# A change to a kernel

A Trainium2 kernel in Tile for eight cores. Each change is traced through the code before it is run; then its result is given, and at the end why.

## The inputs

From the reference program:

~~~python
kernel_name = 'mk_recurrent_d1_jaxref_r8_319757'
~~~

The reference program's inputs, by name, type and shape, before any split over the cores:

~~~text
L0_attn_x: bfloat16 [16, 256, 128]
L0_attn_W_re0: bfloat16 [128, 64]
L0_attn_b_re0: bfloat16 [64]
L0_attn_W_im0: bfloat16 [128, 64]
L0_attn_b_im0: bfloat16 [64]
L0_attn_W_re1: bfloat16 [128, 64]
L0_attn_b_re1: bfloat16 [64]
L0_attn_W_im1: bfloat16 [128, 64]
L0_attn_b_im1: bfloat16 [64]
L0_attn_W_gate: bfloat16 [128, 128]
L0_attn_b_gate: bfloat16 [128]
L0_ffn_Wg: bfloat16 [128, 8]
L0_ffn_bg: bfloat16 [8]
L0_ffn_W1: bfloat16 [8, 128, 512]
L0_ffn_W2: bfloat16 [8, 512, 128]
L0_ffn_W3: bfloat16 [8, 128, 512]
~~~

## The kernel

This version passes the check below.

~~~python
import ml_dtypes
import numpy as np
from concourse import bass, dve_ops, mybir
from concourse.libnrt import (
    PhysicalAddress,
    get_dma_mask_from_physical,
    logical_to_physical_core_id,
)
AF = mybir.ActivationFunctionType
OP = mybir.AluOpType
AX = mybir.AxisListType
BF = mybir.dt.bfloat16
F16 = mybir.dt.float16
F32 = mybir.dt.float32
I32 = mybir.dt.int32
U16 = mybir.dt.uint16
ET = mybir.EngineType
E, D, H = 8, 128, 512
CAP = 256
BIG = 3.38e38
RND16 = 1.5 * 2.0 ** 27
R_SC = (0.999, 0.9)
TH_SC = (0.01, 1.0)
PADC = 264
GRP = ((0, 2), (2, 4), (4, 6), (6, 8))
def input_shard_spec():
    return {"L0_attn_x": (("core_a", "core_b", "hbm"), None, None)}
def _scan_consts():
    p = np.arange(128)
    out = np.zeros((128, 4, 3, 128))
    for s in range(2):
        r, th = R_SC[s], TH_SC[s]
        for i, d in enumerate((-1, 0, 1)):
            k = 2 * (p[None, :] - p[:, None]) + d
            mag = np.where(k >= 0, 0.5 * (1 - r) * r ** np.maximum(k, 0), 0.0)
            out[:, 2 * s, i] = mag * np.cos(th * k)
            out[:, 2 * s + 1, i] = -mag * np.sin(th * k)
    return out.reshape(128, -1).astype(ml_dtypes.bfloat16)
def kernel(tc, ins, outs):
    nc = tc.nc
    out = outs[0]
    P = "L0_attn_"
    x = ins[P + "x"]
    tt_d = nc.inline_tensor(_scan_consts(), name="k_scan")
    pe, act, dve, pool, sp = nc.tensor, nc.scalar, nc.vector, nc.gpsimd, nc.sync
    with (
        tc.sbuf_pool(name="sb", bufs=1) as sb,
        tc.sbuf_pool(name="wk", bufs=5) as wk,
        tc.psum_pool(name="psa", bufs=2) as psA,
        tc.psum_pool(name="psb", bufs=3) as psB,
        tc.psum_pool(name="psy", bufs=1) as psY,
        tc.psum_pool(name="psx", bufs=1) as psX,
    ):
        x_sb = sb.tile([128, 4, 128], BF, name="x_sb")
        recv = [sb.tile([128, 8, 256], BF, name=f"recv{h}") for h in range(2)]
        ctx = tc.manual_schedule(engines={ET.PE, ET.Activation, ET.DVE, ET.Pool})
        ctx.__enter__()
        zero = sb.tile([128, 512], BF, name="zero")
        dve.memset(zero[:], 0.0)
        dif_i = sb.tile([128, 128], I32, name="dif_i")
        pool.iota(dif_i[:], [[1, 128]], base=0, channel_multiplier=-1)
        tie = sb.tile([128, 4, E], I32, name="tie")
        pool.iota(tie[:], [[0, 4], [-1, E]], base=7, channel_multiplier=0)
        e2_i = sb.tile([128, 4, E], I32, name="e2_i")
        pool.iota(e2_i[:], [[0, 4], [2, E]], base=0, channel_multiplier=0)
        eb_i = sb.tile([128, 16], I32, name="eb_i")
        pool.iota(eb_i[:], [[0, 2], [256, E]], base=0, channel_multiplier=0)
        val_i = sb.tile([128, 8], I32, name="val_i")
        pool.iota(val_i[:], [[256, 2], [0, 2], [128, 2]], base=0, channel_multiplier=1)
        it_i = sb.tile([128, 128], I32, name="it_i")
        pool.iota(it_i[:], [[0, 8], [1, 16]], base=0, channel_multiplier=0)
        col_i = sb.tile([128, 128], I32, name="col_i")
        pool.iota(col_i[:], [[16, 128]], base=0, channel_multiplier=0)
        blk_i = sb.tile([128, 8], I32, name="blk_i")
        pool.iota(blk_i[:], [[-16, 8]], base=0, channel_multiplier=1)
        eye = sb.tile([128, 128], BF, name="eye")
        dve.tensor_scalar(eye[:], dif_i[:], 0.0, None, OP.is_equal)
        cen = sb.tile([128, 128], BF, name="cen")
        dve.tensor_scalar(cen[:], dif_i[:], 0.0, 1.0 / 128, OP.is_equal, OP.subtract)
        low = sb.tile([128, 128], BF, name="low")
        dve.tensor_scalar(low[:], dif_i[:], 0.0, None, OP.is_gt)
        one = sb.tile([128, 128], BF, name="one")
        dve.memset(one[:], 1.0)
        eb = sb.tile([128, 4 * E], BF, name="eb")
        dve.tensor_copy(eb[:], e2_i[:].rearrange("p a b -> p (a b)"))
        m75 = sb.tile([128, 4 * E], BF, name="m75")
        dve.memset(m75[:], -7.5 / 128)
        eb75 = sb.tile([128, 16], F32, name="eb75")
        dve.tensor_scalar(eb75[:], eb_i[:], 7.5, None, OP.subtract)
        val = sb.tile([128, 8], F32, name="val")
        dve.tensor_copy(val[:], val_i[:])
        it16 = sb.tile([128, 128], F16, name="it16")
        dve.tensor_scalar(it16[:], it_i[:], 7.5, None, OP.subtract)
        col16 = sb.tile([128, 128], F16, name="col16")
        dve.tensor_copy(col16[:], col_i[:])
        blk_f = sb.tile([128, 8], I32, name="blk_f")
        dve.tensor_scalar(blk_f[:], blk_i[:], 4, None, OP.arith_shift_right)
        sel_i = sb.tile([128, 128], I32, name="sel_i")
        dve.tensor_scalar(sel_i[:], dif_i[:], 15, None, OP.bitwise_and)
        blk = sb.tile([128, 8], F32, name="blk")
        dve.tensor_scalar(blk[:], blk_f[:], 0.0, None, OP.is_equal)
        sel = sb.tile([128, 128], F16, name="sel")
        dve.tensor_scalar(sel[:], sel_i[:], 0.0, None, OP.is_equal)
        eye, cen, low, one = eye[:], cen[:], low[:], one[:]
        it16, col16 = it16[:], col16[:]
        with tc.collective(
            replica_groups=[list(range(8))], shared_outs=[r[:] for r in recv], sems=2
        ) as cc:
            sp.dma_start(
                out=x_sb[:].rearrange("p (b c) d -> p b (c d)", c=2),
                in_=x.rearrange("b (p c) d -> p b (c d)", c=2),
            )
            act.preload_act_table_set("sqrt_and_others")
            wg = sb.tile([128, E], BF, name="wg")
            act.dma_start(out=wg[:], in_=ins["L0_ffn_Wg"][:, :])
            bg = sb.tile([128, E], BF, name="bg")
            act.dma_start(out=bg[:], in_=ins["L0_ffn_bg"][:].partition_broadcast(128))
            wb = sb.tile([128, 4, 64], BF, name="wb")
            bb = sb.tile([128, 4, 64], BF, name="bb")
            pool.memset(bb[:], 0.0)
            names = ("re0", "im0", "re1", "im1")
            for i, nm in enumerate(names):
                pool.dma_start(out=wb[:, i, :], in_=ins[P + "W_" + nm][:, :])
            w1 = sb.tile([128, E, H], BF, name="w1")
            w3 = sb.tile([128, E, H], BF, name="w3")
            w2 = sb.tile([128, E, 4, D], BF, name="w2")
            W1, W3 = (ins["L0_ffn_" + k].rearrange("e d h -> d e h") for k in ("W1", "W3"))
            W2 = ins["L0_ffn_W2"].rearrange("e (p j) d -> p e j d", j=4)
            tt = sb.tile([128, 4, 384], BF, name="tt")
            wgate = sb.tile([128, 128], BF, name="wgate")
            bgate = sb.tile([128, 128], BF, name="bgate")
            pool.memset(bgate[:], 0.0)
            def load_w(lo, hi):
                sl = slice(lo, hi)
                sp.dma_start(out=w1[:, sl], in_=W1[:, sl])
                sp.dma_start(out=w3[:, sl], in_=W3[:, sl])
                sp.dma_start(out=w2[:, sl], in_=W2[:, sl])
            load_w(0, 1)
            load_w(1, 2)
            load_w(2, 4)
            for i, nm in enumerate(names):
                sp.dma_start(out=bb[0:1, i, :], in_=ins[P + "b_" + nm][:].unsqueeze(0))
            load_w(4, 6)
            load_w(6, 8)
            sp.dma_start(out=tt[:].rearrange("p a b -> p (a b)"), in_=tt_d[:, :])
            sp.dma_start(out=wgate[:], in_=ins[P + "W_gate"][:, :])
            sp.dma_start(out=bgate[0:1], in_=ins[P + "b_gate"][:].unsqueeze(0))
            rpe = [pe.shape_register(i) for i in range(16)]
            ract = [[act.shape_register(2 * (i % 8) + k) for k in range(2)] for i in range(16)]
            ryo = [[act.shape_register(16 + 2 * (i % 8) + k) for k in range(2)] for i in range(16)]
            rdve = [[dve.shape_register(2 * i + k) for k in range(2)] for i in range(16)]
            kpe = [pe.to_reg(1)]
            kact = [act.to_reg(v) for v in (1, 2, CAP, PADC, 0)]
            kdve = [dve.to_reg(v) for v in (1, 2, CAP, PADC)]
            why = "counts of at most 256 tokens and their prefix sums, by construction"
            def load(row, eng, mx, mn):
                return nc.values_load_multi_w_load_instructions(
                    row[0:1, :], engines=(eng,), min_val=mn, max_val=mx,
                    skip_runtime_bounds_check_because=why)[1]
            def shapes(eng, regs, k, cnt, lo_, hi_):
                for i in range(lo_, hi_, 2):
                    eng.move_shape(regs[i] + regs[i + 1],
                                   [[(k[0], cnt[j]), (s, k[1]), (k[0], k[0]), (k[0], k[0])]
                                    for j in (i, i + 1) for s in k[2:4]])
            def shapes_y(lo_, hi_):
                k = kact
                for i in range(lo_, hi_, 2):
                    act.move_shape(ryo[i] + ryo[i + 1],
                                   [[(k[0], nact[j]), (st_, k[1]), (k[0], k[0]), (k[0], k[0])]
                                    for j in (i, i + 1) for st_ in (k[4], oact[j])])
            eps = sb.tile([128, 1], F32, name="eps")
            dve.memset(eps[:], 1e-5)
            idx = [sb.tile([128, 4, 34], U16, name=f"idx{b}") for b in range(2)]
            idy = [sb.tile([128, 34], U16, name=f"idy{b}") for b in range(2)]
            yall = [sb.tile([128, 1024], BF, name=f"yall{b}") for b in range(2)]
            y_ps = [psY.tile([128, 512], F32, name=f"y_ps{k}") for k in range(2)]
            def warm(n_):
                for k in range(n_):
                    pe.matmul(y_ps[k % 2][:], zero[:, 0:128], zero[:])
            warm(4)
            rst = sb.tile([128, 2, E], F32, name="rst")
            pool.memset(rst[:], 1.0)
            pool.memset(rst[:, :, 0:1], 0.0)
            for b in range(2):
                pool.memset(idx[b][:, :, 32:34], 0)
                pool.memset(idy[b][:, 32:34], 0)
            pool.memset(yall[0][:], 0.0)
            ps_xt = psB.tile([128, 512], BF, name="ps_xt", tag="B")
            for c in range(4):
                pe.transpose(ps_xt[:, c * 128:(c + 1) * 128], x_sb[:, c, :], eye)
            ps_wg = psB.tile([128, E], F32, name="ps_wg", tag="B")
            pe.matmul(ps_wg[:], cen, wg[:])
            xt = sb.tile([128, 512], BF, name="xt")
            warm(2)
            for i in range(2):
                act.copy(xt[:, i * 256:(i + 1) * 256], ps_xt[:, i * 256:(i + 1) * 256])
            st = sb.tile([128, 4, 6], F32, name="st")
            mv = sb.tile([128, 4, 2], F32, name="mv")
            wghl = sb.tile([128, 2, E], BF, name="wghl")
            for c in range(3):
                dve.bn_stats(st[:, c, :], x_sb[:, c, :])
            dve.tensor_copy(wghl[:, 0, :], ps_wg[:])
            dve.bn_stats(st[:, 3, :], x_sb[:, 3, :])
            dve.tensor_tensor(wghl[:, 1, :], ps_wg[:], wghl[:, 0, :], OP.subtract)
            for c in range(4):
                dve.bn_aggr(mv[:, c, :], st[:, c, :])
            ps_l = psB.tile([128, 4, E], F32, name="ps_l", tag="B")
            for c in range(4):
                for k in range(2):
                    pe.matmul(ps_l[:, c, :], xt[:, c * 128:(c + 1) * 128], wghl[:, k, :],
                              start=(k == 0), stop=(k == 1))
            sd = sb.tile([128, 4, 1], F32, name="sd")
            act.activation(sd[:], mv[:, :, 1:2], AF.Sqrt, bias=eps[:])
            act.preload_act_table_set("silu_and_others")
            rstd = sb.tile([128, 4, 1], F32, name="rstd")
            dve.reciprocal(rstd[:], sd[:])
            nmr = sb.tile([128, 2], F32, name="nmr")
            xn = sb.tile([128, 4, 128], BF, name="xn")
            for c in range(2):
                pool.tensor_scalar(xn[:, c, :], x_sb[:, c, :], mv[:, c, 0:1], rstd[:, c, :],
                                   OP.subtract, OP.mult)
            l0 = sb.tile([128, 4, E], F32, name="l0")
            dve.tensor_tensor(l0[:], ps_l[:], rstd[:].to_broadcast([128, 4, E]), OP.mult)
            dve.scalar_tensor_tensor(nmr[:], mv[:, 2:4, 0], -1.0, rstd[:, 2:4, 0], OP.mult, OP.mult)
            for c in range(2, 4):
                act.activation(xn[:, c, :], x_sb[:, c, :], AF.Identity, bias=nmr[:, c - 2:c - 1],
                               scale=rstd[:, c, :])
            l1 = sb.tile([128, 4, E], F32, name="l1")
            dve.tensor_tensor(l1[:], l0[:], bg[:].unsqueeze(1).to_broadcast([128, 4, E]), OP.add)
            lg = sb.tile([128, 4, E], F32, name="lg")
            dve.scalar_tensor_tensor(lg[:].bitcast(I32), l1[:].bitcast(I32), -8, tie[:],
                                     OP.bitwise_and, OP.bitwise_or)
            m8 = sb.tile([128, 4, 8], F32, name="m8")
            for c in range(4):
                dve.max(m8[:, c, :], lg[:, c, :])
            mk = sb.tile([128, 4, E], BF, name="mk")
            dve.tensor_tensor(mk[:], lg[:], m8[:, :, 1:2].to_broadcast([128, 4, E]), OP.is_ge)
            ps_r = psB.tile([128, 4, E], F32, name="ps_r", tag="B")
            warm(5)
            pe.matmul(ps_r[:].rearrange("p c e -> p (c e)"), one, eb[:], start=True, stop=False)
            pe.matmul(ps_r[:].rearrange("p c e -> p (c e)"), one, m75[:], start=False, stop=False)
            pe.matmul(ps_r[:].rearrange("p c e -> p (c e)"), low,
                      mk[:].rearrange("p c e -> p (c e)"), start=False, stop=False)
            mk4 = mk[:].rearrange("p (b c) e -> p b c e", c=2)
            pe.matmul(ps_r[:].rearrange("p (b c) e -> p b c e", c=2)[:, :, 1, :], one,
                      mk4[:, :, 0, :], start=False, stop=True)
            ps_c = psB.tile([128, 2, E], F32, name="ps_c", tag="B")
            for c in range(2):
                pe.matmul(ps_c[:], one, mk4[:, :, c, :], start=(c == 0), stop=(c == 1))
            warm(1)
            dm = sb.tile([128, 4], F32, name="dm")
            dve.tensor_tensor(dm[:], m8[:, :, 0], m8[:, :, 1], OP.subtract)
            th = sb.tile([128, 4], F32, name="th")
            act.activation(th[:], dm[:], AF.Tanh, scale=0.5)
            oh = sb.tile([128, 2, 4, E], BF, name="oh")
            dve.tensor_tensor(
                oh[:], lg[:].unsqueeze(1).to_broadcast([128, 2, 4, E]),
                m8[:, :, 0:2].rearrange("p q k -> p k q").unsqueeze(3).to_broadcast([128, 2, 4, E]),
                OP.is_equal)
            pr = sb.tile([128, 2, 4, E], F32, name="pr")
            dve.tensor_tensor(pr[:], oh[:], ps_r[:].unsqueeze(1).to_broadcast([128, 2, 4, E]), OP.mult)
            nrow = sb.tile([1, 16], U16, name="nrow")
            dve.tensor_scalar(nrow[:], ps_c[0:1].rearrange("p b e -> p (b e)"), 1.0, None, OP.max)
            pos = sb.tile([128, 8], F32, name="pos")
            dve.tensor_reduce(pos[:], pr[:].rearrange("p k q e -> p (k q) e"), AX.X, OP.add)
            wt = sb.tile([128, 2, 4], F32, name="wt")
            dve.tensor_scalar(wt[:, 0, :], th[:], 0.5, 0.5, OP.mult, OP.add)
            hi = sb.tile([128, 8], F32, name="hi")
            dve.tensor_scalar(hi[:], pos[:], RND16, RND16, OP.add, OP.subtract)
            dve.tensor_scalar(wt[:, 1, :], th[:], -0.5, 0.5, OP.mult, OP.add)
            lo = sb.tile([128, 8], F32, name="lo")
            dve.tensor_tensor(lo[:], pos[:], hi[:], OP.subtract)
            av = sb.tile([128, 8, 128], F16, name="av")
            ob = sb.tile([128, 8, 128], F16, name="ob")
            obc = sb.tile([128, 2, 2, 32], F16, name="obc")
            xw = sb.tile([128, 2, 4, 128], BF, name="xw")
            xwt = [sb.tile([128, 512], BF, name=f"xwt{b}") for b in range(2)]
            xs = [[sb.tile([128, 516], BF, name=f"xs{b}{g}") for g in range(4)] for b in range(2)]
            def weigh(b, eng, c, k):
                q = 2 * b + c
                if eng is act:
                    act.activation(xw[:, k, q, :], xn[:, q, :], AF.Copy, scale=wt[:, k, q:q + 1])
                else:
                    eng.tensor_scalar(xw[:, k, q, :], xn[:, q, :], wt[:, k, q:q + 1], None, OP.mult)
            def weigh_t(b, pool_=psX, tag="X"):
                ps = pool_.tile([128, 2, 2, 128], BF, name="ps_xw", tag=tag)
                for c in range(2):
                    for k in range(2):
                        pe.transpose(ps[:, k, c, :], xw[:, k, 2 * b + c, :], eye)
                return ps
            KC = ((0, 0), (0, 1), (1, 0), (1, 1))
            def kq(b, k, c):
                return k * 4 + 2 * b + c
            def put(b, lo_, hi_, ps):
                dve.tensor_copy(idx[b][:, lo_:hi_, 0:32], ps[:].rearrange("p (g w) -> p g w", w=32))
            def index_a(b, sel_=KC):
                for k, c in sel_:
                    q = kq(b, k, c)
                    dve.tensor_scalar(av[:, q, :], it16, lo[:, q:q + 1], None, OP.is_equal)
            def index_b(b, lo_, hi_, sel_=KC):
                cs_ = slice(lo_ * 32, hi_ * 32)
                for k, c in sel_:
                    q = kq(b, k, c)
                    dve.tensor_scalar(ob[:, q, cs_], col16[:, cs_], hi[:, q:q + 1], val[:, q:q + 1],
                                      OP.is_equal, OP.mult)
            def index_m(b, lo_, hi_):
                ps = psX.tile([128, (hi_ - lo_) * 32], F32, name="ps_i", tag="X")
                cs_ = slice(lo_ * 32, hi_ * 32)
                for n_, (k, c) in enumerate(KC):
                    q = kq(b, k, c)
                    pe.matmul(ps[:], av[:, q, :], ob[:, q, cs_], start=(n_ == 0), stop=(n_ == 3))
                return ps
            def gather(b, lo_, hi_):
                for g in range(lo_, hi_):
                    pool.indirect_copy(xs[b][g][:], xwt[b][:], idx[b][:, g, 0:33], True)
            obq = obc[:].rearrange("p k c w -> p (k c) w")
            q0 = lambda t: t[:].rearrange("p (k b c) -> p k b c", k=2, b=2)[:, :, 0, :]
            dve.tensor_tensor(obc[:], col16[:, 0:32].unsqueeze(1).unsqueeze(1).to_broadcast([128, 2, 2, 32]),
                              q0(hi).unsqueeze(3).to_broadcast([128, 2, 2, 32]), OP.is_equal)
            weigh(0, pool, 0, 1)
            weigh(0, act, 0, 0)
            weigh(0, act, 1, 0)
            weigh(0, act, 1, 1)
            weigh(1, pool, 0, 0)
            weigh(1, pool, 0, 1)
            index_a(0)
            dve.tensor_tensor(obc[:], obc[:], q0(val).unsqueeze(3).to_broadcast([128, 2, 2, 32]), OP.mult)
            ndve = load(nrow, ET.DVE, CAP, 1)
            shapes(dve, rdve, kdve, ndve, 0, 4)
            ps_xn = psB.tile([128, 512], BF, name="ps_xn", tag="B")
            for c in range(4):
                pe.transpose(ps_xn[:, c * 128:(c + 1) * 128], xn[:, c, :], eye)
            xnt = sb.tile([128, 512], BF, name="xnt")
            warm(1)
            ps_xw0 = weigh_t(0, psA, "A")
            xv = lambda b, k: xwt[b][:].rearrange("p (k c) -> p k c", k=2)[:, k, :]
            act.copy(xv(0, 0), ps_xw0[:, 0].rearrange("p c w -> p (c w)"))
            ps_i0 = psB.tile([128, 32], F32, name="ps_i", tag="B")
            for n_, (k, c) in enumerate(KC):
                pe.matmul(ps_i0[:], av[:, kq(0, k, c), :], obq[:, n_, :], start=(n_ == 0), stop=(n_ == 3))
            put(0, 0, 1, ps_i0)
            dve.tensor_copy(xv(0, 1), ps_xw0[:, 1].rearrange("p c w -> p (c w)"))
            gather(0, 0, 1)
            weigh(1, act, 1, 0)
            weigh(1, act, 1, 1)
            npe = load(nrow, ET.PE, CAP, 1)
            for i in range(0, 16, 4):
                pe.move_shape(rpe[i:i + 4], [[(kpe[0], npe[j])] + [(kpe[0], kpe[0])] * 3 for j in range(i, i + 4)])
            nact = load(nrow, ET.Activation, CAP, 1)
            shapes(act, ract, kact, nact, 0, 4)
            act.copy(xnt[:], ps_xn[:])
            index_b(0, 1, 4)
            bt = sb.tile([128, 4, 256], BF, name="bt")
            ps_bt = {}
            def bt_mm(i, cc_):
                if cc_ == 0:
                    ps_bt[i] = psX.tile([128, 2, 256], F32, name="ps_b", tag="X")
                c = 2 * i + cc_
                pe.matmul(ps_bt[i][:, cc_, :], xnt[:, c * 128:(c + 1) * 128],
                          wb[:].rearrange("p a b -> p (a b)"), start=True, stop=False)
                pe.matmul(ps_bt[i][:, cc_, :], one, bb[:].rearrange("p a b -> p (a b)"),
                          start=False, stop=True)
            def bt_cp(i):
                act.copy(bt[:, 2 * i:2 * i + 2], ps_bt[i][:])
            h2 = sb.tile([128, 2, 256], BF, name="h2")
            ps_h = {}
            htok = sb.tile([128, 512], BF, name="htok")
            def conv(c_out, s):
                if c_out == 0 and s == 0:
                    ps_h[0] = psX.tile([128, 2, 2, 128], F32, name="ps_h", tag="X")
                btv = bt[:].rearrange("p (b c) w -> p b c w", c=2)
                n_ = 0
                for ri in range(2):
                    k = 2 * s + ri
                    for c in range(2):
                        blk_ = 1 - c + c_out
                        pe.matmul(ps_h[0][:, :, c_out, s * 64:(s + 1) * 64],
                                  tt[:, k, blk_ * 128:(blk_ + 1) * 128],
                                  btv[:, :, c, k * 64:(k + 1) * 64],
                                  start=(n_ == 0), stop=(n_ == 3))
                        n_ += 1
            def conv2():
                act.copy(htok[:], ps_h[0][:].rearrange("p b c d -> p (b c d)"))
            def h_t():
                ps_h[1] = psX.tile([128, 512], BF, name="ps_t", tag="X")
                for q in range(4):
                    pe.transpose(ps_h[1][:, q * 128:(q + 1) * 128], htok[:, q * 128:(q + 1) * 128], eye)
            def h_cp():
                act.copy(h2[:].rearrange("p b w -> p (b w)"), ps_h[1][:])
            hbg = sb.tile([128, 128], BF, name="hbg")
            tg = sb.tile([128, 2, 256], BF, name="tg")
            s_g = sb.tile([128, 2, 2, 128], BF, name="s_g")
            ps_g = {}
            def gate(b):
                if b == 0:
                    ps_g[0] = psX.tile([128, 4, 128], F32, name="ps_g", tag="X")
                for q in (2 * b, 2 * b + 1):
                    pe.matmul(ps_g[0][:, q, :], h2[:, q // 2, (q % 2) * 128:(q % 2 + 1) * 128], wgate[:],
                              start=True, stop=False)
                    pe.matmul(ps_g[0][:, q, :], one, hbg[:], start=False, stop=True)
            def gate_a():
                act.activation(tg[:].rearrange("p b w -> p (b w)"), ps_g[0][:].rearrange("p q d -> p (q d)"), AF.Tanh)
            ps_s = {}
            def gate_s(b):
                dve.scalar_tensor_tensor(s_g[:, b].rearrange("p c d -> p (c d)"), tg[:, b, :], 1.0,
                                         htok[:, b * 256:(b + 1) * 256], OP.add, OP.mult)
            dif = sb.tile([128, 2, 2, E], F32, name="dif")
            dsel = sb.tile([128, 2, 4, E], F32, name="dsel")
            dps = sb.tile([128, 8], F32, name="dps")
            cps = sb.tile([128, 8], F32, name="cps")
            cbk = sb.tile([128, 8, 8], F16, name="cbk")
            def compact(step):
                if step == -1:
                    dve.tensor_scalar(hbg[:], bgate[:], 0.5, None, OP.mult)
                elif step == 0:
                    be = lambda t: t.rearrange("p (b o e) -> p b o e", b=2, o=1).to_broadcast([128, 2, 2, E])
                    pool.tensor_tensor(dif[:], be(off[:]), be(eb75[:]), OP.subtract)
                elif step == 1:
                    pool.tensor_tensor(dsel[:], oh[:],
                                      dif[:].rearrange("p b c e -> p (b c) e").unsqueeze(1).to_broadcast([128, 2, 4, E]),
                                      OP.mult)
                elif step == 2:
                    d3 = dsel[:].rearrange("p k q e -> p (k q) e")
                    for w_ in (4, 2):
                        pool.tensor_tensor(d3[:, :, 0:w_], d3[:, :, 0:w_], d3[:, :, w_:2 * w_], OP.add)
                    pool.tensor_tensor(dps[:].unsqueeze(2), d3[:, :, 0:1], d3[:, :, 1:2], OP.add)
                elif step == 3:
                    pool.tensor_tensor(cps[:], dps[:], pos[:], OP.add)
                elif step == 4:
                    pool.tensor_tensor(cbk[:], cps[:].unsqueeze(2).to_broadcast([128, 8, 8]),
                                      blk[:].unsqueeze(1).to_broadcast([128, 8, 8]), OP.mult)
                elif step == 5:
                    ps_j = ps_s["j"] = psB.tile([128, 2, 2, 16], F32, name="ps_j", tag="B")
                    pe.matmul(ps_j[:].rearrange("p k b c -> p (k b c)"), sel[:],
                              cbk[:].rearrange("p q w -> p (q w)"))
                else:
                    ps_j = ps_s["j"]
                    for b in range(2):
                        dve.tensor_copy(idy[b][:, 0:32].rearrange("p (k c) -> p k c", k=2), ps_j[:, :, b, :])
            inc = sb.tile([128, 16], F32, name="inc")
            off = sb.tile([128, 16], F32, name="off")
            orow = sb.tile([1, 16], U16, name="orow")
            def offsets():
                dve.tensor_tensor_scan(inc[:], rst[:].rearrange("p b e -> p (b e)"),
                                       ps_c[:].rearrange("p b e -> p (b e)"), 0.0, OP.mult, OP.add)
                dve.tensor_tensor(off[:], inc[:], ps_c[:].rearrange("p b e -> p (b e)"), OP.subtract)
                dve.tensor_scalar(orow[:], off[0:1, :], float(CAP), None, OP.add)
            units = [(b, e) for b in range(2) for e in range(E)]
            hid = {}
            def up(i, jp):
                b, e = units[i]
                g = e // 2
                xe = xs[b][g][:, (e - GRP[g][0]) * CAP:(e - GRP[g][0] + 1) * CAP].shape_from_register(rpe[i])
                pa = psA.tile([128, 2, CAP], F32, name="pa", tag="A")
                pb = psB.tile([128, 2, CAP], F32, name="pb", tag="B")
                for w, pt in ((w1, pa), (w3, pb)):
                    we = w[:, e, :].rearrange("d (p j) -> d j p", j=4)
                    for jj in range(2):
                        pe.matmul(pt[:, jj, :].shape_from_register(rpe[i]), we[:, 2 * jp + jj, :], xe)
                sa = wk.tile([128, 2, PADC], BF, name="sa")
                act.activation(sa[:, :, 0:CAP].shape_from_register(ract[i][1]),
                               pa[:].shape_from_register(ract[i][0]), AF.Silu)
                hd = wk.tile([128, 2, PADC], BF, name="hd")
                dve.custom_op(dve_ops.TENSOR_MUL_SAT,
                              out=hd[:, :, 0:CAP].shape_from_register(rdve[i][1]),
                              in0=pb[:].shape_from_register(rdve[i][0]),
                              in1=sa[:, :, 0:CAP].shape_from_register(rdve[i][1]),
                              s0=BIG, s1=-BIG)
                hid[i, jp] = hd
            def down(i, jp):
                b, e = units[i]
                hd = hid.pop((i, jp))
                yp = y_ps[i % 2][:, 0:CAP]
                for jj in range(2):
                    j = 2 * jp + jj
                    pe.matmul(yp.shape_from_register(rpe[i]), w2[:, e, j, :],
                              hd[:, jj, 0:CAP].shape_from_register(rpe[i]),
                              start=(j == 0), stop=(j == 3))
                if jp == 1:
                    ready.append(i)
            ready = []
            def evac():
                while ready:
                    i = ready.pop(0)
                    act.activation(yall[units[i][0]][:].shape_from_register(ryo[i][1]),
                                   y_ps[i % 2][:].unsqueeze(1).to_broadcast([128, 2, 512]).shape_from_register(ryo[i][0]), AF.Copy)
            ygs, accs, sgs = {}, {}, {}
            def fin_gather(h):
                yg = ygs[h] = sb.tile([128, 516], BF, name=f"yg{h}")
                pool.indirect_copy(yg[:], yall[h][:, CAP:CAP + 512], idy[h][:, 0:33], True)
            def fin_acc(h):
                yg = ygs[h]
                acc = accs[h] = psB.tile([128, 2, 128], F32, name="acc", tag="B")
                pe.matmul(acc[:], eye, xn[:, 2 * h:2 * h + 2, :], start=True, stop=False)
                for c in range(2):
                    for k in range(2):
                        o = k * 256 + c * 128
                        pe.matmul(acc[:, c, :], yg[:, o:o + 128], eye, start=False, stop=(c + k == 2))
            def fin_silu(h):
                g = sgs[h] = wk.tile([128, 2, 128], BF, name="g")
                act.activation(g[:], accs[h][:], AF.Silu)
            def fin_send(h):
                g = sgs[h]
                sg = wk.tile([128, 2, 128], BF, name="sg")
                dve.tensor_tensor(sg[:], g[:], s_g[:, h], OP.mult)
                mine = sb.tile([128, 256], BF, name=f"mine{h}")
                dve.tensor_tensor(mine[:].rearrange("p (c d) -> p c d", c=2), sg[:],
                                  x_sb[:, 2 * h:2 * h + 2, :], OP.add)
                rows = out[:, :, :].rearrange("(r h) (p c) d -> h p r (c d)", h=2, c=2)[h]
                for arm in tc.SwitchCoreId([ET.Pool, ET.SP], n=256):
                    me = arm.logical % 8
                    base = arm.logical - me
                    ph = int(arm) % 128
                    if me == 0:
                        tot = 0
                        for r in range(1, 8):
                            src = logical_to_physical_core_id(base + r, arm.node_id_4, trn_type="TRN2")
                            tot += bin(get_dma_mask_from_physical(src, ph)).count("1")
                        cc.wait_entry_barrier(synchronizes=[recv[h][:]])
                        cc.wait_inc(cc.sems[h], tot, acquire=[recv[h][:]])
                        sp.dma_start(out=rows[:, 0, :], in_=mine[:])
                        sp.dma_start(out=rows[:, 1:, :], in_=recv[h][:, 1:, :])
                    else:
                        dst = logical_to_physical_core_id(base, arm.node_id_4, trn_type="TRN2")
                        pa = PhysicalAddress.from_phys(dst, node_id=arm.node_id_4)
                        cc.remote_dma(recv[h][:, me, :], mine[:], remote_sem=cc.sems[h],
                                      pid=pa.pnc, routing_id=pa.rid,
                                      dma_engine_mask=get_dma_mask_from_physical(ph, dst))
            tmp = {}
            def sh(eng, i):
                shapes(*((act, ract, kact, nact) if eng is act else (dve, rdve, kdve, ndve)), i, i + 4)
            def xw1_t():
                tmp["xw1"] = weigh_t(1, psB, "B")
            def xw1_cp():
                act.copy(xwt[1][:], tmp["xw1"][:].rearrange("p k c w -> p (k c w)"))
            def idx_m():
                tmp["i1"] = index_m(1, 0, 4)
            def idx_put():
                put(1, 0, 4, tmp["i1"])
                gather(1, 0, 1)
                for st_ in range(5):
                    compact(st_)
                gather(1, 1, 4)
            pre = {
                1: lambda: xw1_cp(),
                3: lambda: sh(dve, 4),
                4: lambda: sh(act, 4),
                5: lambda: shapes_y(4, 8),
                9: lambda: (idx_put(), sh(dve, 8)),
                10: lambda: sh(act, 8),
                12: lambda: bt_cp(0),
                13: lambda: shapes_y(8, 12),
                14: lambda: sh(dve, 12),
                15: lambda: bt_cp(1),
                16: lambda: sh(act, 12),
                18: lambda: compact(6),
                21: lambda: shapes_y(12, 16),
                20: lambda: conv2(),
                22: lambda: (h_cp(), compact(-1)),
                25: lambda: gate_a(),
                26: lambda: gate_s(0),
                27: lambda: (fin_silu(0), gate_s(1)),
                28: lambda: fin_send(0),
            }
            post = {
                0: lambda: index_a(1, KC[2:3]),
                1: lambda: index_a(1, KC[3:]),
                2: lambda: index_b(1, 0, 4, KC[:1]),
                3: lambda: index_b(1, 0, 4, KC[1:2]),
                4: lambda: index_b(1, 0, 4, KC[2:3]),
                5: lambda: index_b(1, 0, 4, KC[3:]),
                8: lambda: idx_m(),
                10: lambda: bt_mm(0, 0),
                11: lambda: bt_mm(0, 1),
                13: lambda: bt_mm(1, 0),
                14: lambda: bt_mm(1, 1),
                15: lambda: conv(0, 0),
                16: lambda: (conv(0, 1), compact(5)),
                17: lambda: conv(1, 0),
                18: lambda: conv(1, 1),
                20: lambda: (h_t(), fin_gather(0)),
                23: lambda: gate(0),
                24: lambda: gate(1),
                25: lambda: fin_acc(0),
            }
            warm(2)
            xw1_t()
            tmp["i0"] = index_m(0, 1, 4)
            index_a(1, KC[:2])
            put(0, 1, 4, tmp["i0"])
            offsets()
            gather(0, 1, 4)
            halves = [(i, jp) for i in range(len(units)) for jp in range(2)]
            LAG = 3
            for t in range(len(halves) + LAG):
                if t < len(halves):
                    i, jp = halves[t]
                    pre.get(t, lambda: None)()
                    up(i, jp)
                    post.get(t, lambda: None)()
                if t == 2:
                    oact = load(orow, ET.Activation, 768, 256)
                    shapes_y(0, 4)
                evac()
                if t >= LAG:
                    down(*halves[t - LAG])
            evac()
            fin_gather(1)
            fin_acc(1)
            fin_silu(1)
            fin_send(1)
            ctx.__exit__(None, None, None)
~~~

## The check

Each version is built for the chip and then run in the instruction-level simulator with its race detector on. The run must end, and the outputs must be finite and agree with the reference within bounds. A version can fail by a data race, a semaphore race, a deadlock, NaN or inf, wrong values, a read of memory that it has not written, or a refusal by the build. The simulator fills memory that was never written with NaN and refuses most reads of bytes that still belong to an earlier tile. Tile gives a tile its slot at its first write; tiles of one tag take their slots in the order in which the code first writes them, while other ready work may be reordered; a deadlock over slots is found when the kernel is built. The race detector takes semaphore waits and drains, with what follows from them, as order. Queue order serves between TensorE's matmuls and transposes, except in the row-tile case below; on another engine it does not order a compute instruction's write after an earlier compute instruction's read, whatever the distance. It also counts as data races, when nothing orders them, two engines on one PSUM bank and 32-partition quadrant, reads included; two matmuls from different row tiles of one tiling mode into one bank and quadrant; and two Pool instructions in which different Q7 cores both read or both write the same 16 partitions, the cores being counted from each operand's start partition. A wait on an engine's compute instruction covers its earlier compute instructions. Most reads of SBUF or PSUM bytes last written under another tensor's name are refused, padding included.

## Change 1, to the kernel above

~~~diff
--- before.py
+++ after.py
@@ -47,9 +47,9 @@
         tc.sbuf_pool(name="sb", bufs=1) as sb,
         tc.sbuf_pool(name="wk", bufs=5) as wk,
         tc.psum_pool(name="psa", bufs=2) as psA,
-        tc.psum_pool(name="psb", bufs=3) as psB,
+        tc.psum_pool(name="psb", bufs=2) as psB,
         tc.psum_pool(name="psy", bufs=1) as psY,
-        tc.psum_pool(name="psx", bufs=1) as psX,
+        tc.psum_pool(name="psx", bufs=2) as psX,
     ):
         x_sb = sb.tile([128, 4, 128], BF, name="x_sb")
         recv = [sb.tile([128, 8, 256], BF, name=f"recv{h}") for h in range(2)]
@@ -141,8 +141,8 @@
             for i, nm in enumerate(names):
                 sp.dma_start(out=bb[0:1, i, :], in_=ins[P + "b_" + nm][:].unsqueeze(0))
             load_w(4, 6)
+            sp.dma_start(out=tt[:].rearrange("p a b -> p (a b)"), in_=tt_d[:, :])
             load_w(6, 8)
-            sp.dma_start(out=tt[:].rearrange("p a b -> p (a b)"), in_=tt_d[:, :])
             sp.dma_start(out=wgate[:], in_=ins[P + "W_gate"][:, :])
             sp.dma_start(out=bgate[0:1], in_=ins[P + "b_gate"][:].unsqueeze(0))
             rpe = [pe.shape_register(i) for i in range(16)]
@@ -184,7 +184,6 @@
             for b in range(2):
                 pool.memset(idx[b][:, :, 32:34], 0)
                 pool.memset(idy[b][:, 32:34], 0)
-            pool.memset(yall[0][:], 0.0)
             ps_xt = psB.tile([128, 512], BF, name="ps_xt", tag="B")
             for c in range(4):
                 pe.transpose(ps_xt[:, c * 128:(c + 1) * 128], x_sb[:, c, :], eye)
@@ -204,7 +203,7 @@
             dve.tensor_tensor(wghl[:, 1, :], ps_wg[:], wghl[:, 0, :], OP.subtract)
             for c in range(4):
                 dve.bn_aggr(mv[:, c, :], st[:, c, :])
-            ps_l = psB.tile([128, 4, E], F32, name="ps_l", tag="B")
+            ps_l = psX.tile([128, 4, E], F32, name="ps_l", tag="X")
             for c in range(4):
                 for k in range(2):
                     pe.matmul(ps_l[:, c, :], xt[:, c * 128:(c + 1) * 128], wghl[:, k, :],
@@ -244,7 +243,7 @@
             mk4 = mk[:].rearrange("p (b c) e -> p b c e", c=2)
             pe.matmul(ps_r[:].rearrange("p (b c) e -> p b c e", c=2)[:, :, 1, :], one,
                       mk4[:, :, 0, :], start=False, stop=True)
-            ps_c = psB.tile([128, 2, E], F32, name="ps_c", tag="B")
+            ps_c = psX.tile([128, 2, E], F32, name="ps_c", tag="X")
             for c in range(2):
                 pe.matmul(ps_c[:], one, mk4[:, :, c, :], start=(c == 0), stop=(c == 1))
             warm(1)
@@ -303,8 +302,8 @@
                     q = kq(b, k, c)
                     dve.tensor_scalar(ob[:, q, cs_], col16[:, cs_], hi[:, q:q + 1], val[:, q:q + 1],
                                       OP.is_equal, OP.mult)
-            def index_m(b, lo_, hi_):
-                ps = psX.tile([128, (hi_ - lo_) * 32], F32, name="ps_i", tag="X")
+            def index_m(b, lo_, hi_, pool_=psX, tag="X"):
+                ps = pool_.tile([128, (hi_ - lo_) * 32], F32, name="ps_i", tag=tag)
                 cs_ = slice(lo_ * 32, hi_ * 32)
                 for n_, (k, c) in enumerate(KC):
                     q = kq(b, k, c)
@@ -335,7 +334,7 @@
             ps_xw0 = weigh_t(0, psA, "A")
             xv = lambda b, k: xwt[b][:].rearrange("p (k c) -> p k c", k=2)[:, k, :]
             act.copy(xv(0, 0), ps_xw0[:, 0].rearrange("p c w -> p (c w)"))
-            ps_i0 = psB.tile([128, 32], F32, name="ps_i", tag="B")
+            ps_i0 = psA.tile([128, 32], F32, name="ps_i", tag="A")
             for n_, (k, c) in enumerate(KC):
                 pe.matmul(ps_i0[:], av[:, kq(0, k, c), :], obq[:, n_, :], start=(n_ == 0), stop=(n_ == 3))
             put(0, 0, 1, ps_i0)
@@ -430,7 +429,7 @@
                     pool.tensor_tensor(cbk[:], cps[:].unsqueeze(2).to_broadcast([128, 8, 8]),
                                       blk[:].unsqueeze(1).to_broadcast([128, 8, 8]), OP.mult)
                 elif step == 5:
-                    ps_j = ps_s["j"] = psB.tile([128, 2, 2, 16], F32, name="ps_j", tag="B")
+                    ps_j = ps_s["j"] = psX.tile([128, 2, 2, 16], F32, name="ps_j", tag="X")
                     pe.matmul(ps_j[:].rearrange("p k b c -> p (k b c)"), sel[:],
                               cbk[:].rearrange("p q w -> p (q w)"))
                 else:
@@ -490,7 +489,7 @@
                 pool.indirect_copy(yg[:], yall[h][:, CAP:CAP + 512], idy[h][:, 0:33], True)
             def fin_acc(h):
                 yg = ygs[h]
-                acc = accs[h] = psB.tile([128, 2, 128], F32, name="acc", tag="B")
+                acc = accs[h] = psX.tile([128, 2, 128], F32, name="acc", tag="X")
                 pe.matmul(acc[:], eye, xn[:, 2 * h:2 * h + 2, :], start=True, stop=False)
                 for c in range(2):
                     for k in range(2):
@@ -530,7 +529,7 @@
             def sh(eng, i):
                 shapes(*((act, ract, kact, nact) if eng is act else (dve, rdve, kdve, ndve)), i, i + 4)
             def xw1_t():
-                tmp["xw1"] = weigh_t(1, psB, "B")
+                tmp["xw1"] = weigh_t(1)
             def xw1_cp():
                 act.copy(xwt[1][:], tmp["xw1"][:].rearrange("p k c w -> p (k c w)"))
             def idx_m():
@@ -538,58 +537,57 @@
             def idx_put():
                 put(1, 0, 4, tmp["i1"])
                 gather(1, 0, 1)
-                for st_ in range(5):
+                for st_ in range(3, 5):
                     compact(st_)
                 gather(1, 1, 4)
             pre = {
                 1: lambda: xw1_cp(),
                 3: lambda: sh(dve, 4),
                 4: lambda: sh(act, 4),
-                5: lambda: shapes_y(4, 8),
+                5: lambda: bt_cp(0),
+                6: lambda: shapes_y(4, 8),
+                8: lambda: bt_cp(1),
                 9: lambda: (idx_put(), sh(dve, 8)),
                 10: lambda: sh(act, 8),
-                12: lambda: bt_cp(0),
                 13: lambda: shapes_y(8, 12),
                 14: lambda: sh(dve, 12),
-                15: lambda: bt_cp(1),
-                16: lambda: sh(act, 12),
-                18: lambda: compact(6),
-                21: lambda: shapes_y(12, 16),
-                20: lambda: conv2(),
-                22: lambda: (h_cp(), compact(-1)),
+                16: lambda: conv2(),
+                17: lambda: (compact(6), sh(act, 12)),
+                20: lambda: h_cp(),
+                21: lambda: (shapes_y(12, 16), compact(-1)),
                 25: lambda: gate_a(),
-                26: lambda: gate_s(0),
-                27: lambda: (fin_silu(0), gate_s(1)),
+                26: lambda: (gate_s(0), fin_silu(0)),
+                27: lambda: gate_s(1),
                 28: lambda: fin_send(0),
             }
             post = {
                 0: lambda: index_a(1, KC[2:3]),
                 1: lambda: index_a(1, KC[3:]),
-                2: lambda: index_b(1, 0, 4, KC[:1]),
-                3: lambda: index_b(1, 0, 4, KC[1:2]),
-                4: lambda: index_b(1, 0, 4, KC[2:3]),
-                5: lambda: index_b(1, 0, 4, KC[3:]),
+                2: lambda: (index_b(1, 0, 4, KC[:1]), bt_mm(0, 0)),
+                3: lambda: (index_b(1, 0, 4, KC[1:2]), bt_mm(0, 1)),
+                4: lambda: (index_b(1, 0, 4, KC[2:3]), bt_mm(1, 0)),
+                5: lambda: (index_b(1, 0, 4, KC[3:]), bt_mm(1, 1)),
                 8: lambda: idx_m(),
-                10: lambda: bt_mm(0, 0),
-                11: lambda: bt_mm(0, 1),
-                13: lambda: bt_mm(1, 0),
-                14: lambda: bt_mm(1, 1),
-                15: lambda: conv(0, 0),
-                16: lambda: (conv(0, 1), compact(5)),
-                17: lambda: conv(1, 0),
-                18: lambda: conv(1, 1),
-                20: lambda: (h_t(), fin_gather(0)),
-                23: lambda: gate(0),
-                24: lambda: gate(1),
-                25: lambda: fin_acc(0),
+                11: lambda: conv(0, 0),
+                12: lambda: conv(0, 1),
+                13: lambda: conv(1, 0),
+                14: lambda: conv(1, 1),
+                15: lambda: compact(5),
+                18: lambda: h_t(),
+                20: lambda: fin_gather(0),
+                22: lambda: gate(0),
+                23: lambda: gate(1),
+                24: lambda: fin_acc(0),
             }
             warm(2)
             xw1_t()
-            tmp["i0"] = index_m(0, 1, 4)
+            tmp["i0"] = index_m(0, 1, 4, psB, "B")
             index_a(1, KC[:2])
             put(0, 1, 4, tmp["i0"])
             offsets()
             gather(0, 1, 4)
+            for st_ in range(3):
+                compact(st_)
             halves = [(i, jp) for i in range(len(units)) for jp in range(2)]
             LAG = 3
             for t in range(len(halves) + LAG):
~~~

### Trace

1. The hunks, in diff order.
   - psB goes from 3 to 2 slots and psX from 1 to 2.
   - The `tt` DMA moves ahead of `load_w(6, 8)`.
   - `pool.memset(yall[0][:], 0.0)` goes.
   - `ps_l`, `ps_c`, `ps_j`, `acc` and the `xw1` transpose move from tag B to tag X.
   - The first `ps_i0` moves from B to A, and `index_m(0, 1, 4)` moves to B.
   - `compact` steps 0 to 2 move ahead of the loop; steps 3 and 4 stay in `idx_put`.
   - The `pre` and `post` tables move `bt_mm`, `bt_cp`, `conv`, `conv2`, `h_t`, `h_cp`, `gate`, `fin_acc`, `fin_silu`, `shapes_y(4, 8)`, `sh(act, 12)`, `compact(5)`, `compact(6)` and `compact(-1)`.

2. Bank count. Tag A has 2 slots, B has 2, `y_ps0` and `y_ps1` take 2, and X has 2, which makes 8. The Trainium skill gives PSUM 8 banks of 2 KiB per partition. The largest tiles, `pa`, `pb`, `ps_b`, `ps_h`, `ps_g`, `y_ps0` and `y_ps1`, are 512 fp32 = 2048 bytes, one bank each. The sum is exactly full and fits.

3. Can tag B deadlock with two slots? First writes run `ps_xt`, `ps_wg`, `ps_r`, `ps_xn`, `ps_i` (of `index_m(0, 1, 4)`), then `pb` of t=0, 1, and so on.
   - `ps_r` needs `ps_xt` free: both `act.copy(xt...)` come earlier.
   - `ps_xn` needs `ps_wg` free: the two `wghl` reads come earlier.
   - `ps_i` needs `ps_r` free: its reader `pr` comes earlier.
   - `pb` of t=0 needs `ps_xn` free: `act.copy(xnt[:], ps_xn[:])` stands before `index_b(0, 1, 4)`.
   - `pb` of t=1 needs `ps_i` free: `put(0, 1, 4, tmp["i0"])` stands before the loop.
   - From t=2, `pb` of t needs the custom op of t-2, which stands earlier in the written order.

   Every release lies earlier in the written order, so no cycle forms.

4. Tag A: `ps_xw0`, `ps_i0`, `pa` of t=0, `pa` of t=1. The two `pa` tiles need both slots back: `ps_xw0` is freed by its two readers, the ACT copy `xv(0, 0)` and the DVE copy `xv(0, 1)`. `ps_i0` is freed by `put(0, 0, 1, ps_i0)`. All are issued before the loop.

5. Tag X takes the most new tenants: `ps_l`, `ps_c`, `xw1`, `ps_b` 0, `ps_b` 1, `ps_i` of `idx_m`, `ps_h`, `ps_j`, `ps_t`, `ps_g`, `acc` 0, `acc` 1. Each needs the tenant two places before it to be released.
   - `xw1` needs `ps_l`: read by `l0`, long before.
   - `ps_b` 0 at post 2 needs `ps_c`: its last readers are in `offsets()`, before the loop.
   - `ps_b` 1 at post 4 needs `xw1`: `xw1_cp` at pre 1.
   - `idx_m` at post 8 needs `ps_b` 0: `bt_cp(0)` at pre 5.
   - `ps_h` at post 11 needs `ps_b` 1: `bt_cp(1)` at pre 8.
   - `ps_j` at post 15 needs `ps_i`: `idx_put` at pre 9.
   - `ps_t` at post 18 needs `ps_h`: `conv2` at pre 16.
   - `ps_g` at post 22 needs `ps_j`: `compact(6)` at pre 17.
   - `acc` 0 at post 24 needs `ps_t`: `h_cp` at pre 20.
   - `acc` 1 after the loop needs `ps_g`: `gate_a` at pre 25.

   The suspected slot deadlock is closed for all twelve.

6. Is any value read before its producer in the new tables?
   - `bt_cp(0)` at pre 5 follows `bt_mm(0, 0)` and `(0, 1)` at posts 2 and 3. `bt_cp(1)` at pre 8 follows posts 4 and 5.
   - `conv` at posts 11 to 14 reads all of `bt`, complete at pre 8; `tt` only arrives sooner on its queue.
   - `conv2` at pre 16 follows the fourth conv at post 14, `h_t` at 18 follows it, and `h_cp` is at 20.
   - `gate(0)` at post 22 reads `h2` (pre 20) and `hbg` (`compact(-1)` at pre 21).
   - `gate_a` at pre 25 follows `gate(1)` at post 23.
   - `gate_s(0)` and `fin_silu(0)` at pre 26 follow `gate_a` and `fin_acc(0)` (post 24).
   - `fin_send(0)` at pre 28 reads `s_g[:, 0]` and `g`, both from 26.

7. The moved `compact` steps. Step 0 reads `off`, written by `offsets()` just above, and `eb75`. Step 1 reads `oh` and `dif`; step 2 folds `dsel` into `dps`. Steps 3 and 4 at pre 9 read `dps`, `pos` and `blk`. All are SBUF operands on Pool over 128 partitions, so no PSUM access and no shifted core mapping appears. `compact(5)` at post 15 reads `cbk`, and `compact(6)` at pre 17 fills `idy` before `fin_gather(0)` at post 20.

8. Shape registers. `shapes_y(4, 8)` at pre 6 needs `oact`, loaded at t=2. Unit 4 is evacuated at t=2·4+5=13, so its registers are ready. `sh(act, 12)` at pre 17 rewrites the slots of units 4 to 7, last used by `up` at t=15, and first serves t=24. `shapes_y(12, 16)` stays at 21, after unit 7's evacuation at t=19.

9. Without the memset, does `fin_gather(0)` read unwritten bytes of `yall[0]`? It reads columns 256 to 767. Each `evac` writes n columns at 0 and n columns at `oact` = off + 256, in two rows of the shape `(oact[j], k[1])`. The `tie` bits make the eight logits distinct, so `is_ge` against the second maximum marks exactly two per token, and counts sum to 256·2=512 per b. The prefix sums therefore tile 256..767 without a hole. A zero count, raised to 1, writes one spare column that a later nonempty expert overwrites, or column 768 at the end, inside 1024.

10. Timing of that coverage: unit 7 has halves t=14 and 15, its second `down` is at t=18, and its `evac` is at t=19. `fin_gather(0)` is issued at t=20, so all eight units precede it. The padding indices 32 and 33 of `idy` are 0, which names column 256, also written. The memset was redundant for coverage, so no NaN read follows.

11. Accumulation bits: the Trainium skill says a `first_mm` clears a whole bank's bits per quadrant, so two groups open at once in one bank and quadrant must not both use `first_mm`. `ps_h` runs its four groups one after another, each closed at `n_ == 3`. Interleaved `up`, `down` and `ps_j` matmuls use other banks. `acc` opens with one start over all 256 columns and only adds afterwards. No group is cut short.

12. Weighing: no fault was met. The riskiest new access is the gather over the no longer cleared `yall[0]`, closed by counts summing to 512 and by `evac()` at t=19. Second is tag X with two slots, closed by the releases in step 5. The forecast is that the version builds, runs to the end and agrees with the reference.

Verdict before the run: it passes the check (chance of passing: 91 in 100).

### Result

The version passed the check.

## Why change 1 passed

A near version deadlocked:

~~~text
concourse.bass_interp.DeadlockException: Deadlock detected!
Tile ps_i_521 (needed by I-522, InstMatmult from kernel.py::310) is waiting for a slot of tag 'X' of pool 'psx' (bufs=2); all of that tag's slots are held by ps_c_316, ps_xw_516.
If the tiles on a line above must be live at the same time, raise bufs= for their tag or give some of them another tag.
Core 0, ins I-523, InstMatmult from kernel.py::310 deadlocked waiting for instruction I-522, InstMatmult from kernel.py::310 to start in instruction I-523
Core 0, ins I-524, InstMatmult from kernel.py::310 deadlocked waiting for instruction I-523, InstMatmult from kernel.py::310 to start in instruction I-524
[cut]
~~~

From that version to this one:

~~~diff
--- before.py
+++ after.py
@@ -303,6 +303,6 @@
                     dve.tensor_scalar(ob[:, q, cs_], col16[:, cs_], hi[:, q:q + 1], val[:, q:q + 1],
                                       OP.is_equal, OP.mult)
-            def index_m(b, lo_, hi_):
-                ps = psX.tile([128, (hi_ - lo_) * 32], F32, name="ps_i", tag="X")
+            def index_m(b, lo_, hi_, pool_=psX, tag="X"):
+                ps = pool_.tile([128, (hi_ - lo_) * 32], F32, name="ps_i", tag=tag)
                 cs_ = slice(lo_ * 32, hi_ * 32)
                 for n_, (k, c) in enumerate(KC):
@@ -582,5 +582,5 @@
             warm(2)
             xw1_t()
-            tmp["i0"] = index_m(0, 1, 4)
+            tmp["i0"] = index_m(0, 1, 4, psB, "B")
             index_a(1, KC[:2])
             put(0, 1, 4, tmp["i0"])
~~~

The tightest place is tag X of psX with two slots, just before the loop. `ps_c` is still live there: `offsets()` reads it in the scan into `inc` and in the subtraction into `off`. `xw1_t()` takes the other slot, and `xw1_cp` reads that tile only at `pre` 1.

The line that keeps this right is `tmp["i0"] = index_m(0, 1, 4, psB, "B")`. In tag B the new `ps_i` follows `ps_r` and `ps_xn`; it takes the slot of `ps_r`, whose reader `pr` is written much earlier.

The near version called `index_m(0, 1, 4)`, so `ps_i` asked for a third X slot. Its message names the holders, `ps_c_316` and `ps_xw_516`. The readers that would free either one come later in the code: `offsets()` stands after `put(0, 1, 4, tmp["i0"])`, and `xw1_cp` is in the loop. DVE is in the `manual_schedule` engines, so likely its written order holds: that `put` waits for the matmuls into `ps_i`, the matmuls wait for a slot, and `offsets()` waits behind the `put`.

The loop's X tenants each find the tenant two places back already read. Dropping the memset of `yall[0]` is safe because the eight counts of a batch sum to 512 and tile columns 256 to 767.

The trace in hindsight. The forecast was right. Steps 3 and 5 decided it: step 3 places `ps_i` in tag B after `ps_r`, and step 5 lists the X tenants without it, each with its release.

Step 9 is true in its clause on empty experts: "A zero count, raised to 1, writes one spare column that a later nonempty expert overwrites, or column 768 at the end". Its start is the next nonempty expert's start, so that expert overwrites it; only trailing empties reach 768, which holds.

The result settles the open doubts about the unwritten `yall[0]` columns, the moved `compact` steps and the full eight banks, in the simulator; the chip was not run.

To carry over. When PSUM slots move between tags and a tile is allocated before its predecessors' readers are written, list each tag's first writes in code order and check that the tile one slot-count earlier has its last reader written before that point.
